# A change to a kernel

A Trainium2 kernel in raw Bass. Each change is traced through the code before it is run; then its result is given, and at the end why.

## The inputs

From the reference program:

~~~python
kernel_name = 'mk_conv_attn_hybrid_d2_conv_nhwc768_r4_7e7bc7'
~~~

The reference program's inputs, by name, type and shape:

~~~text
x: float32 [8, 32, 32, 192]
L0_conv_qkv_w: float32 [192, 576]
L0_conv_qkv_b: float32 [576]
L0_conv_proj_w: float32 [192, 192]
L0_conv_proj_b: float32 [192]
L0_conv_rel_pos_h: float32 [63, 16]
L0_conv_rel_pos_w: float32 [63, 16]
L1_attn_Wq: float32 [192, 192]
L1_attn_bq: float32 [192]
L1_attn_Wk: float32 [192, 192]
L1_attn_bk: float32 [192]
L1_attn_Wv: float32 [192, 192]
L1_attn_bv: float32 [192]
L1_ffn_W1: float32 [16, 192, 192]
L1_ffn_b1: float32 [16, 192]
L1_ffn_W2: float32 [16, 192, 192]
L1_ffn_b2: float32 [16, 192]
L1_ffn_Wg: float32 [16, 192]
L1_ffn_bg: float32 [16]
~~~

## The kernel

This version passes the check below. Parts that the changes do not touch are left out, as marked.

~~~python
from contextlib import ExitStack
import concourse.bass as bass
import numpy as np
from concourse import mybir
F32 = mybir.dt.float32
F16 = mybir.dt.float16
I32 = mybir.dt.int32
ALU = mybir.AluOpType
ACT = mybir.ActivationFunctionType
AX = mybir.AxisListType
P = 128
B, HI, WI, C = 8, 32, 32, 192
L = HI * WI
T = B * L
NH, HD = 12, 16
GH = 4
NG = NH // GH
STEPS = B * NG
CC = C // 2
KT = L // P
QH = L // 512
VW = 2 * HD
REL = HI + WI
PAIR = 2 * L
ROUNDS = T // PAIR
NCH = 3
GROUPS = 32
MAXSCALE = 64.0
E_N = 16
def make_identity(nc, pool, ident, done):
    nc.gpsimd.memset(ident[:, :], 0.0).then_inc(done, 1)
# ... lines 32 to 38 stand in the diff
    KR = RH + (8 if rel else 0)
    NA = 2 if rel else 1
    MR = 64
    BLK = QH * KT
    UNITS = GH * KT
    HALVES = 2 * UNITS
    PER_BLK = HALVES // BLK
    MAXBLK = BLK - 3
    EARLY = PER_BLK * (BLK - MAXBLK)
    ITERS = STEPS // 2
    with ExitStack() as ctx:
        def sb(n, shape, dt):
            return ctx.enter_context(nc.sbuf_tensor(f"{name}_{n}", shape, dt))
        def sem(n):
            return ctx.enter_context(nc.semaphore(f"{name}_{n}"))
# ... lines 54 to 83 stand in the diff
        exped = sem("exped")
        pvdone = sem("pvdone")
        ring_full = sem("ring_full")
        ring_free = sem("ring_free")
        maxed = sem("maxed")
# ... lines 89 to 91 left out
        stored = [sem(f"stored{i}") for i in range(QH)]
        TERMS = ((0, 0), (0, 1), (1, 0)) if rel else ((0, 0), (0, 1), (1, 0), (1, 1))
        NLOAD = ((NA + 1) * 3 + NA * 3 + 2) if rel else 2 * 4 + 2
        NLOADM = 2 * (2 + 2 + 3) if rel else 2 * 2 * 4
        NROW = NA
        CONSTS = 16 * 2 * (11 if rel else 1)
        NREL = 6
        SCORES, PVS, HALFS = 2 * BLK, BLK, QH
        def jobs_of(u, first, last):
            after = [[] for _ in range(BLK + 1)]
            for blk in range(BLK):
# ... lines 103 to 105 left out
            if not (last and u == 1):
                after[MAXBLK].insert(2, ("rows",))
            after[KT + 2].append(("back", 0, 0))
            if not (first and u == 0):
                after[2].append(("back", -1, 1))
            if last and u == 1:
                after[BLK].append(("back", 0, 1))
            return after
        FIRST = [("max", j, 0) for j in range(HALVES)] + [("rows",)] + [("max", j, 1) for j in range(EARLY)]
        PROLOGUE = len(FIRST)
        def number(first, last):
            at, out = 0, []
# ... lines 118 to 126 left out
        JOBS_LAST, _ = number(False, True)
# ... lines 128 to 154 left out
        def _(pool):
            def load_terms(s, buf, n):
                at = slice(HD * n, HD * n + HD)
                for c in range(NA):
                    pool.dma_start(A[buf][c][at, :, :], qk(s, TERMS[n][0], 0)).then_inc(loaded[buf], 16)
                pool.dma_start(K[buf][at, :, :], qk(s, TERMS[n][1], 1)).then_inc(loaded[buf], 16)
            def load_rel(s, buf, c, half):
                w, h = QR + WI * half, RH + 4 * half
                pool.dma_start(A[buf][c][w:w + WI, :, :], rel_w(s, half)).then_inc(loaded[buf], 16)
                if half == 0:
                    pool.dma_start(A[buf][c][RH:RH + 8, :, :], RLH[s, c].rearrange("i (k h) t -> (i k) h t", h=GH))\
                        .then_inc(loaded[buf], 16)
            def load_values(s, buf, part):
                x = slice(KT // 2 * part, KT // 2 * part + KT // 2)
                pool.dma_start(V[buf][:, x, :, :], VN[s][:, x, :, :]).then_inc(loaded[buf], 16)
            def load_max_terms(s, buf, r, n):
                of = slice(64 * r + HD * n, 64 * r + HD * n + HD)
                pool.dma_start(AM[buf][0][of, :, :], qk_pair(s, TERMS[n][0], 0, r)).then_inc(loadedm[buf], 16)
                pool.dma_start(KM[buf][of, :, :], qk_pair(s, TERMS[n][1], 1, r)).then_inc(loadedm[buf], 16)
            def load_max_rel(s, buf, r, half):
                am, at = AM[buf][half], 64 * r
                if half == 1:
                    pool.dma_start(am[at:at + HD, :, :], qk_pair(s, 0, 0, r)).then_inc(loadedm[buf], 16)
                pool.dma_start(am[at + HD:at + HD + WI, :, :],
                               RL[s, 0].rearrange("(k r p) t -> r k p t", p=2, r=2)[r]).then_inc(loadedm[buf], 16)
                pool.dma_start(am[at + HD + WI:at + 64, :, :],
                               RLH[s].rearrange("x i (k r p) t -> i r x k (p t)", p=2, r=2)[0, r, 4 * half:4 * half + 4])\
                    .then_inc(loadedm[buf], 16)
            def load_maxima(s, buf, blk):
                if rel:
                    if blk == 0:
                        load_max_terms(s, buf, 0, 0)
                        load_max_terms(s, buf, 1, 0)
                    elif blk < 5:
                        load_max_rel(s, buf, blk % 2, (blk - 1) // 2)
                elif blk < 8:
                    load_max_terms(s, buf, blk % 2, blk // 2)
            def load(s, buf, blk):
                if rel:
                    if blk in (5, 6, 7):
                        load_terms(s, buf, blk - 5)
                    elif blk in (8, 9, 10, 11):
                        load_rel(s, buf, blk % 2, (blk - 8) // 2)
                elif blk in (8, 9, 10, 11):
                    load_terms(s, buf, blk - 8)
# ... lines 200 to 211 stand in the diff
                    pool.wait_ge(pvdone, s * PVS + blk + 2)
                    nc.gpsimd.sem_inc(paced, 1)
                    if not last:
                        load_maxima(s + 2, u, blk)
                    load(s + 1, 1 - u, blk)
# ... lines 217 to 221 left out
        def _(sp):
            def row_of_maxima(buf, free):
                sp.wait_ge(ring_free, free)
                for c in range(NA):
                    sp.dma_start(A[buf][c][R:R + 1, :, :].rearrange("o h (t q) -> o (h t) q", q=P), MT[:, :])\
                      .then_inc(mrow, 16)
            def rel_rows(s, buf, blk):
                c, kt, qh = blk % 2, blk % KT, blk // KT
                sp.wait_ge(scores, s * SCORES + 2 * (blk - 2) + 2)
                cols = slice(512 * qh, 512 * qh + 512)
                sp.dma_start(A[buf][c][RH:RH + 8, :, cols],
                             RLH[s, kt].rearrange("i (k h) t -> (i k) h t", h=GH)[:, :, cols]).then_inc(relrow[c], 16)
            def store(s, qh, base, n):
                sp.wait_ge(ring_free, base + n + 4)
                sp.dma_start(OD[s][:, 4 * qh:4 * qh + 4, :],
                             OS[:, qh, :, :].rearrange("p (t h) d -> p t (h d)", t=4)).then_inc(stored[qh], 16)
            for qh in range(QH):
                nc.sync.sem_inc(stored[qh], 16)
# ... lines 240 to 264 stand in the diff
                more = not (last and u == 1)
                if early is not None and u == 0 and not first:
                    early.tokens(sp, (i - 1) * early.per, ROUNDS * PAIR // P - (ITERS - 2) * early.per if last else early.per)
                for blk in range(BLK):
                    if rel and blk % KT < KT - 2:
                        rel_rows(s, u, blk + 2)
                    if early is not None and first and blk % 5 == 3:
                        sp.wait_ge(pvdone, s * PVS + blk + 2)
                        early.weights(sp, u, blk // 5)
                    if early is not None and last and u == 0 and blk == 6:
                        for qh in range(QH):
                            sp.wait_ge(stored[qh], 16 + 16 * 2 * NG)
                    if early is not None and last and u == 0 and blk in range(6, 12):
                        sp.wait_ge(pvdone, s * PVS + blk + 2)
                        early.attn(sp, OD, blk - 6)
                    if blk == 4 and not (first and u == 0):
                        store(s - 1, 1, base, back_number(jobs, u, -1, 1))
                    if blk == KT + 4:
# ... lines 283 to 294 left out
            for qh in range(QH):
                sp.wait_ge(stored[qh], 16 * STEPS + 16)
        @block.tensor
        def _(pe):
            def job(jn, j, base, slot, free, buf, halves, rows):
                pe.wait_ge(ring_free, base + free)
                if j[0] == "max":
                    r, half, p, qt, _ = max_of(j[1])
                    b = (buf + j[2]) % 2
                    at = slice(64 * r, 64 * r + MR)
                    mm = nc.tensor.matmul(psR[:, slot, :], AM[b][half][at, p, P * qt:P * qt + P],
                                          KM[b][at, p, 512 * half:512 * half + 512], start=True, stop=True)
                elif j[0] == "rows":
                    pe.wait_ge(maxed, rows + 1)
# ... lines 309 to 332 left out
            def step(i, u, jobs, base, first, last, slot, free):
# ... lines 334 to 337 left out
                for blk in range(BLK):
                    kt, qh = blk % KT, blk // KT
                    if blk == MAXBLK and not last:
                        pe.wait_ge(loadedm[u], i * (16 * NLOADM) + 32 * NLOADM)
# ... lines 342 to 344 left out
                    def some(part):
                        for jn, j in part:
                            job(jn, j, base, slot(jn), free(jn), u, halves, s + 1)
                    def last_pv():
                        if blk >= 1:
                            pv(u, blk - 1, blks, halves)
                        elif not (first and u == 0):
                            pv(1 - u, BLK - 1, blks - BLK, halves - QH)
# ... lines 353 to 357 left out
                if last and u == 1:
                    pv(u, BLK - 1, blks, halves)
                    for jn, j in jobs[u][BLK]:
                        job(jn, j, base, slot(jn), free(jn), u, halves, s + 1)
            pe.wait_ge(const_done, 2)
            if rel:
                pe.wait_ge(const_km[0], 16 * 6)
            pe.wait_ge(loadedm[0], 16 * NLOADM)
            for n, j in enumerate(FIRST):
                if n == HALVES + 1:
                    pe.wait_ge(loadedm[1], 16 * NLOADM)
                    if rel:
                        pe.wait_ge(const_km[1], 16 * 6)
# ... lines 371 to 373 left out
                step(0, u, JOBS_FIRST, BASE0, True, False, lambda n: first_slot(BASE0 + n), lambda n: n + 1)
            with pe.Fori(1, ITERS - 1) as i:
                for u in range(2):
                    step(i, u, JOBS, base_of(i), False, False, slot_of, slot_free)
            for u in range(2):
# ... lines 379 to 384 stand in the diff
                act.wait_ge(pvdone, s * PVS + KT * (qh + 1) + 2)
                if before is not None:
                    act.wait_ge(ring_free, before + 4)
                nc.scalar.copy(OT[:, qh, :], psO[:, :]).then_inc(otc, 1)
            def step(i, u, first, last, before):
                s = 2 * i + u
                for n in range(2 * BLK):
                    blk, pair = n // 2, n % 2
# ... lines 393 to 395 left out
                    nc.scalar.activation(PT[:, blk % 2, 2 * pair:2 * pair + 2, :], psS[:, b0:b0 + 2, :], ACT.Exp,
                                         scale=scale).then_inc(exped, 1)
                    if n == 1 and not (first and u == 0):
                        copy_out(s - 1, 1, before(u - 1, 1))
                    if n == 2 * KT + 1:
# ... lines 401 to 427 left out
        def _(dve):
            nc.vector.sem_inc(pvdone, 2)
            nc.vector.sem_inc(ring_free, 3)
            def job(jn, j, base, slot, buf, steps):
                dve.wait_ge(ring_full, base + jn + 1)
                if j[0] == "max":
                    r, half, p, qt, unit = max_of(j[1])
                    mx = MX[(buf + j[2]) % 2]
                    nc.vector.tensor_reduce(mx[:, unit, half:half + 1], psR[:, slot, :], AX.X, ALU.max)\
                        .then_inc(ring_free, 1)
                    if j[1] == HALVES - 1:
                        dve.wait_ge(ring_free, base + jn + 4)
                        nc.vector.tensor_tensor(MC[:, :], mx[:, :, 0], mx[:, :, 1], ALU.max).then_inc(maxed, 1)
                elif j[0] == "rows":
                    if steps is not None:
                        dve.wait_ge(mrow, steps * (16 * NROW) + 16 * NROW)
                    nc.vector.tensor_scalar(MT[:, :], psR[0:UNITS, slot, 0:P], -1.0 / MAXSCALE, None, ALU.mult)\
                        .then_inc(ring_free, 1)
                else:
                    qh, half = j[2], steps * QH + j[1] * QH + j[2]
                    o = psR[:, slot, :].rearrange("p (x v) -> p x v", v=VW)
                    dve.wait_ge(ring_free, base + jn + 3)
                    nc.vector.reciprocal(RC[:, :, :], o[:, :, HD:HD + 1]).then_inc(recips, 1)
                    dve.wait_ge(recips, half + 1)
                    dve.wait_ge(stored[qh], steps * 16 + (16 * j[1] + 16))
                    nc.vector.tensor_tensor(OS[:, qh, :, :], o[:, :, 0:HD], RC[:, :, :].to_broadcast([P, 4 * GH, HD]),
                                            ALU.mult).then_inc(ring_free, 1)
            for n, j in enumerate(FIRST):
# ... lines 456 to 459 left out
                        job(jn, j, base, slot(jn), u, 2 * i + u)
            for u in range(2):
                step(0, u, JOBS_FIRST, BASE0, lambda n: first_slot(BASE0 + n))
            with dve.Fori(1, ITERS - 1) as i:
                for u in range(2):
# ... lines 465 to 471 stand in the diff
    EPS = 1e-5
    with ExitStack() as ctx:
        def sb(n, shape, dt=F32):
            return ctx.enter_context(nc.sbuf_tensor(f"{name}_{n}", shape, dt))
        def ps(n, shape):
            return ctx.enter_context(nc.psum_tensor(f"{name}_{n}", shape, F32))
        def sem(n):
# ... lines 479 to 490 stand in the diff
        psR = ps("psR", [P, 4, 512])
        PROJ = [psV[:, 0, :], psV[:, 1, :], psR[:, 0, :], psR[:, 1, :]]
        wload = sem("wload")
        preset = sem("preset")
        xload = sem("xload")
        xnorm = sem("xnorm")
        qps = sem("qps")
        qf = sem("qf")
        vps = sem("vps")
# ... lines 500 to 511 stand in the diff
            D = sb("between", [CC, 4])
            D2 = sb("spread", [CC, 4])
            GM = sb("gmean", [CC, 4])
# ... lines 515 to 522 stand in the diff
            q2 = sem("q2")
            XS = range(0, HI, RX)
            BANKS = ([(g, hw, x0, 64 * g) for hw in range(2) for x0 in XS for g in range(2)] +
                     [(2, hw, x0, 64 * hw) for x0 in XS for hw in range(2)])
            dchain = sem("dchain")
            DC = 7
            gps = sem("gps")
# ... lines 530 to 542 stand in the diff
            MV = sb("meanvar", [P, NT, 2])
            VE = sb("variance", [P, NT])
            HALF = sb("half", [P, NT])
            RS = sb("rstd", [P, NT])
            ident = sb("ident", [P, P])
            made = sem("made")
            oload = sem("oload")
            xb = sem("xb")
            otp = sem("otp")
            ots = sem("ots")
            pps = sem("pps")
            x2 = sem("x2")
# ... lines 555 to 561 stand in the diff
        def rel_views(g, half, hw, x0, bank):
            src = psR[:, bank, :].rearrange("p (b x y) -> p b x y", b=2, x=RX)
            dst = RH[g][half][:, hw, :].rearrange("p (b h w) -> p b h w", b=2, h=HI)
            if hw == 0:
                return [dst[:, b, x0:x0 + RX, :] for b in range(2)], [src[:, b] for b in range(2)]
            return ([dst[:, b, :, x0:x0 + RX] for b in range(2)],
                    [src[:, b].rearrange("p x y -> p y x") for b in range(2)])
        block = ctx.enter_context(nc.Block())
        @block.sync
        def _(sp):
            for dst, src in ((WQK, W["wqk"].rearrange("(c p) n -> p c n", p=CC)),
                             (WV, W["wv"].rearrange("(c p) n -> p c n", p=CC)),
                             (SC, CONST["sc"])):
                sp.dma_start(dst[:], src).then_inc(wload, 16)
            with nc.allow_non_contiguous_dma(reason="biases, once"):
                sp.dma_start(BQK[:, :], W["bqk"].rearrange("(m p) -> p m", p=P)).then_inc(wload, 16)
            for t in range(2):
                sp.dma_start(BV2[:, C * t:C * t + C], W["bv"].rearrange("(o n) -> o n", o=1).to_broadcast([P, C]))\
                  .then_inc(wload, 16)
            if first:
                sp.dma_start(G[:, :], CONST["group"]).then_inc(wload, 16)
                sp.wait_ge(preset, 3)
                for r in range(2):
                    for h in range(GH):
                        for hw in range(2):
                            row = 64 * r + HD * h
                            with nc.allow_non_contiguous_dma(reason="a small table, once"):
                                sp.dma_start(RT[row:row + HD, hw, :, h], W["relT"][hw]).then_inc(wload, 16)
            else:
                sp.dma_start(WP[:], W["proj_w"].rearrange("(c p) n -> p c n", p=CC)).then_inc(wload, 16)
                sp.dma_start(BP[:, :], W["proj_b"].rearrange("(o n) -> o n", o=1).to_broadcast([P, C]))\
                  .then_inc(wload, 16)
            nc.sync.sem_inc(qkst, 16)
            nc.sync.sem_inc(vst, 16)
            nc.sync.sem_inc(rst if first else x2st, 16)
            def store_half(j, m, half):
                sp.wait_ge((hi, lo)[half], j * NCH + m + 1 + half)
                nc.sync.sem_inc(gate, 1)
                for r in range(2):
                    kind, g = (2 * m + r) // NG, (2 * m + r) % NG
                    dst = QK.rearrange("(b g) i k c t -> b g i k c t", g=NG)[bass.ds(2 * j, 2), g, half, kind]
                    sp.dma_start(dst.rearrange("b c t -> c b t"), HL[half][64 * r:64 * r + 64, m, :]
                                 .rearrange("p (b t) -> p b t", b=2)).then_inc(qkst, 16)
            with sp.Fori(0, ROUNDS) as j:
                if not first:
                    for q in range(4):
                        sp.wait_ge(x2, j * NT + 4 * (q + 1) + 4)
                        nc.sync.sem_inc(gate, 1)
                        dst = X2[bass.ds(j * PAIR + q * 512, 512), :].rearrange("(t p) c -> p t c", p=P)
                        sp.dma_start(dst, X[:, 4 * q:4 * q + 4, :]).then_inc(x2st, 16)
                for m, half in ((0, 0), (0, 1), (1, 0), (1, 1), (2, 0)):
                    store_half(j, m, half)
                    if first and m == 1:
                        sp.dma_start(Q2[64:P, half, :], HL[half][0:64, 1, :]).then_inc(q2, 16)
                sp.wait_ge(vt, j * (NT // 2) + NT // 2 + 2)
                nc.sync.sem_inc(gate, 1)
                for b in range(2):
                    for g in range(NG):
                        sp.dma_start(VN[j * (2 * NG) + (b * NG + g)],
                                     VT[:, b * KT:b * KT + KT, GH * g:GH * g + GH, :]).then_inc(vst, 16)
                if first:
                    for g in range(NG):
                        sp.wait_ge(rlo, j * NR + (2 * NR // NG, NR)[g // 2] + 4)
                        nc.sync.sem_inc(gate, 1)
                        for half in range(2):
                            for b in range(2):
                                s = j * (2 * NG) + (b * NG + g)
                                sp.dma_start(RLH[s].rearrange("x i c t -> i x c t")[half],
                                             RH[g][half][:, 0, b * L:b * L + L]).then_inc(rst, 16)
                                sp.dma_start(RL[s, half], RH[g][half][:, 1, b * L:b * L + L]).then_inc(rst, 16)
                        if g == NG // 2:
# ... lines 633 to 644 stand in the diff
            if first:
                nc.gpsimd.memset(RT[:, :, :, :], 0.0).then_inc(preset, 1)
            else:
                make_identity(nc, pool, ident, made)
            pool.wait_ge(wload, NW)
            pool.wait_ge(preset, 3 if first else 2)
            with pool.Fori(0, ROUNDS) as j:
                if first:
                    pool.wait_ge(xnorm, j * PIECES + 1)
                    nc.gpsimd.sem_inc(gate, 1)
                    src = IN[:, bass.ds(j * PAIR, PAIR)].rearrange("(c p) t -> p c t", p=CC)
                    pool.dma_start(X[:, :, :], src).then_inc(xload, 16)
                    pool.wait_ge(dchain, j * DC + DC)
                    nc.gpsimd.tensor_tensor(RS[:, :], VE[:, :], HALF[:, :], ALU.pow).then_inc(rsq, 1)
                else:
                    pool.wait_ge(x2st, j * 64 + 16)
                    pool.wait_ge(xnorm, j * PIECES + 1)
                    nc.gpsimd.sem_inc(gate, 1)
                    for b in range(2):
                        for g in range(NG):
                            pool.dma_start(O[:, KT * b:KT * b + KT, GH * HD * g:GH * HD * g + GH * HD],
                                           ON[j * (2 * NG) + (b * NG + g)])\
                                .then_inc(oload, 16)
                    pool.dma_start(X[:, :, :], IN[bass.ds(j * PAIR, PAIR), :].rearrange("(t p) c -> p t c", p=P))\
                        .then_inc(xload, 16)
                    pool.wait_ge(xload, j * 16 + 16)
                    nc.gpsimd.tensor_tensor(X[:, :, :], X[:, :, :], BP[:, :].rearrange("p (o c) -> p o c", o=1)
                                            .to_broadcast([P, NT, C]), ALU.add).then_inc(xb, 1)
                    for q in range(NT // 4):
# ... lines 674 to 679 stand in the diff
            if first:
                pe.wait_ge(split, 2)
            else:
                pe.wait_ge(made, 2)
            def group_mean(n, j, src):
                pe.wait_ge(dchain, j * DC + (2, 6)[n])
                nc.tensor.matmul(psR[0:CC, n, 0:4], G[:, :], src, start=True, stop=True).then_inc(gps, 1)
            def turn_attn(i, j):
                if i == 0:
                    pe.wait_ge(oload, j * 96 + 96)
                    pe.wait_ge(qf, j * (4 * NCH) + 2)
                    pe.wait_ge(vt, j * (NT // 2) + 2)
                pe.wait_ge(ots, j * NT + i + 1)
                for c in range(2):
                    mm = nc.tensor.transpose(psQ[0:CC, i % 2, P * c:P * c + P], O[:, i, CC * c:CC * c + CC], ident[:, :])
# ... lines 695 to 701 left out
            def turn_x(i, j):
                pe.wait_ge(xm, j * NT + i + 1)
                if i >= 2:
                    pe.wait_ge(xnorm, j * NT + i)
                for c in range(2):
                    mm = nc.tensor.transpose(psR[0:CC, 2 + i % 2, P * c:P * c + P], XM[:, i, CC * c:CC * c + CC],
                                             ident[:, :])
                mm.then_inc(xtp, 1)
            def round_of(j, last):
# ... lines 711 to 722 left out
                for m in range(NCH):
                    for q in range(PAIR // 512):
                        if first and m == 0 and q % 2 == 0:
                            pe.wait_ge(xnorm, j * PIECES + (q + 3))
                        pe.wait_ge(qf, j * (4 * NCH) + (n + 1))
# ... lines 728 to 747 left out
                if first:
                    for n in range(0, NR, 2):
                        if n == 0:
                            pe.wait_ge(hi, j * NCH + 1)
                            pe.wait_ge(lo, j * NCH + 2)
                        if n == 2 * NR // NG:
                            pe.wait_ge(q2, j * 32 + 32)
                            pe.wait_ge(hi, j * NCH + 2)
                            pe.wait_ge(lo, j * NCH + 3)
# ... lines 757 to 783 left out
        def _(act):
            nc.scalar.sem_inc(qf, 2)
            act.wait_ge(wload, NW)
            if first:
                nc.scalar.copy(RTS[0][:, :, :, :], RT[:, :, :, :]).then_inc(split, 1)
# ... lines 789 to 791 left out
            with act.Fori(0, ROUNDS) as j:
# ... lines 793 to 808 left out
                act.wait_ge(lo, j * NCH + 1)
                if first:
                    act.wait_ge(rlo, j * NR + 4)
                for m in range(NCH + 1):
                    for q in range(PAIR // 512 if m < NCH else 0):
                        act.wait_ge(qps, j * (4 * NCH) + (n + 1))
                        nc.scalar.activation(QF[:, m, 512 * q:512 * q + 512], psQ[:, n % 2, :], ACT.Identity,
                                             bias=BQK[:, m:m + 1], scale=1.0).then_inc(qf, 1)
                        n += 1
                    if m == 1:
                        act.wait_ge(qkst, j * 192 + 16)
                    if m > 0:
                        act.wait_ge(qf, j * (4 * NCH) + (4 * m + 2))
                        nc.scalar.activation(HL[0][:, m - 1, :], QF[:, m - 1, :], ACT.Identity,
                                             scale=SC[:, m - 1:m]).then_inc(hi, 1)
                if first:
                    act.wait_ge(rst, j * 384 + 16)
# ... lines 826 to 832 left out
        def _(dve):
            nc.vector.memset(VT[:, :, :, :], 1.0).then_inc(preset, 1)
# ... lines 835 to 878 left out
            def residual_and_norm(j):
                dve.wait_ge(xb, j + 1)
                for q in range(NT // 4 + 1):
                    tiles = range(4 * q, 4 * q + 4)
                    at = j * (3 * NT // 4) + 3 * q
                    if q < NT // 4:
                        for t in tiles:
                            dve.wait_ge(pps, j * NT + (t + 1))
                            nc.vector.tensor_tensor(X[:, t, :], PROJ[t % 4][:, 0:C], X[:, t, :], ALU.add).then_inc(x2, 1)
# ... lines 888 to 891 left out
                        dve.wait_ge(st, at + 1)
# ... lines 893 to 896 left out
                        dve.wait_ge(st, at + 2)
                        nc.vector.tensor_scalar(VE[:, 4 * q:4 * q + 4], MV[:, 4 * q:4 * q + 4, 1], EPS, None, ALU.add)\
                            .then_inc(st, 1)
                    if q > 0:
                        dve.wait_ge(rsq, j * (NT // 4) + q)
                        for t in range(4 * q - 4, 4 * q):
                            nc.vector.tensor_scalar(XM[:, t, :], X[:, t, :], MV[:, t, 0:1], RS[:, t:t + 1],
                                                    ALU.subtract, ALU.mult).then_inc(xm, 1)
            def low_half(j, m, tokens=slice(0, PAIR)):
                dve.wait_ge(hi, j * NCH + m + 1)
                dve.wait_ge(qkst, j * 192 + 16)
                half = nc.vector.scalar_tensor_tensor(HL[1][:, m, tokens], QF[:, m, tokens], SC[:, m:m + 1],
# ... lines 909 to 913 left out
            def round_of(j, last):
# ... lines 915 to 922 left out
                dve.wait_ge(vst, j * 96 + 16)
                for n in range(NT // 2):
# ... lines 925 to 929 left out
                    nc.vector.tensor_tensor(
                        VT[:, 2 * n:2 * n + 2, :, 0:HD].rearrange("p t h d -> p (t h) d"),
                        psV[:, n % 2, 0:2 * C].rearrange("p (x d) -> p x d", d=HD),
                        BV2[:, :].rearrange("p (x d) -> p x d", d=HD), ALU.add).then_inc(vt, 1)
                if not first:
                    low_half(j, 1)
                else:
                    for n, (g, hw, x0, _) in enumerate(BANKS):
                        if n % 4 == 3 and n // 4 < PAIR // 512:
                            at = 512 * (n // 4)
# ... lines 940 to 942 left out
                        high, _ = rel_views(g, 0, hw, x0, n % 4)
# ... lines 944 to 961 left out
CM = C + 2
EMPTY = 1 << 20
def route(nc, name, early, ON, WG, BG, X3, SLOTS, TR, IXA):
    NT = PAIR // P
    EPS = 1e-5
    with ExitStack() as ctx:
        def sb(n, shape, dt=F32):
            return ctx.enter_context(nc.sbuf_tensor(f"{name}_{n}", shape, dt))
        def ps(n, shape):
            return ctx.enter_context(nc.psum_tensor(f"{name}_{n}", shape, F32))
        def sem(n):
            return ctx.enter_context(nc.semaphore(f"{name}_{n}"))
        XR = early.X
        Os = [early.O, sb("attn", [P, 2, NG, KT, GH * HD])]
        XT = sb("xT", [CC, 2, PAIR])
# ... lines 977 to 979 left out
        HALF = sb("half", [P, NT, 1])
# ... lines 981 to 997 left out
        TRI = sb("before", [P, P])
        ONE = sb("ones", [P, P])
        ident = sb("ident", [P, P])
# ... lines 1001 to 1022 left out
        oload = [early.ol, sem("oload")]
# ... lines 1024 to 1039 left out
        NM = 4
# ... lines 1041 to 1045 left out
        def _(sp):
# ... lines 1047 to 1052 left out
            sp.dma_start(BGs[:, :], BG.rearrange("(o n) -> o n", o=1).to_broadcast([P, E_N])).then_inc(wload, 16)
# ... lines 1054 to 1064 left out
            sp.wait_ge(x3st, ROUNDS * 16)
        @block.gpsimd
        def _(pool):
# ... lines 1068 to 1078 left out
            nc.gpsimd.iota(IDF[:, :], [[P, ROUNDS * NT]], base=0, channel_multiplier=1, **exact).then_inc(made, 1)
# ... lines 1080 to 1103 left out
            pool.wait_ge(scat, ROUNDS * 16 * NT)
# ... lines 1105 to 1108 left out
        def _(pe):
# ... lines 1110 to 1114 left out
            def logits(r):
                pe.wait_ge(x3, r + 1)
                for t in range(NT):
# ... lines 1118 to 1120 left out
                    for c in range(2):
                        at = 2 * P * (t % 2) + P * c
# ... lines 1123 to 1146 left out
            pe.wait_ge(ch, ROUNDS * CH)
# ... lines 1148 to 1151 left out
            nc.tensor.transpose(psC[0:1, 0:P], TL[:, :], ident[:, :]).then_inc(fin, 1)
            pe.wait_ge(fin, 19)
            nc.tensor.transpose(psK[:, 0:NTILE], SLF[:, :], ident[0:NTILE, 0:NTILE]).then_inc(fin, 1)
        @block.scalar
        def _(act):
# ... lines 1157 to 1165 left out
        def _(dve):
            dve.wait_ge(made, NMADE)
            dve.wait_ge(early.xl, early.XDONE)
            nc.vector.tensor_copy(IDI[:, :], IDF[:, :]).then_inc(ids, 1)
            def normalise(r):
                X, at = XR[:, tiles(r), :], r * NM
# ... lines 1172 to 1180 left out
                dve.wait_ge(nm, at + 1)
# ... lines 1182 to 1184 left out
                dve.wait_ge(nm, at + 2)
                if r >= 1:
                    dve.wait_ge(rsq, r)
                nc.vector.tensor_copy(X[:, :, C:C + 1], MV[:, :, 0:1]).then_inc(nm, 1)
                nc.vector.tensor_scalar(VE[:, :, :], MV[:, :, 1:2], EPS, None, ALU.add).then_inc(nm, 1)
            def choose(r):
# ... lines 1191 to 1195 left out
                X = XR[:, tiles(r), :]
# ... lines 1197 to 1237 left out
            def step(at, ins):
                ins.then_inc(fin, 1)
                dve.wait_ge(fin, at)
# ... lines 1241 to 1262 left out
def experts(nc, name, X3, W, wl, WDONE, TLs, IXA, OUT):
# ... lines 1264 to 1267 left out
    with ExitStack() as ctx:
        def sb(n, shape, dt=F32):
            return ctx.enter_context(nc.sbuf_tensor(f"{name}_{n}", shape, dt))
        def ps(n, shape):
            return ctx.enter_context(nc.psum_tensor(f"{name}_{n}", shape, F32))
        def sem(n):
            return ctx.enter_context(nc.semaphore(f"{name}_{n}"))
# ... lines 1275 to 1277 left out
        XM = sb("xm", [P, 2, C])
# ... lines 1279 to 1282 left out
        ident = sb("ident", [P, P])
# ... lines 1284 to 1292 left out
        xm = sem("xm")
# ... lines 1294 to 1304 left out
        def _(pool):
# ... lines 1306 to 1338 left out
        def _(pe):
# ... lines 1340 to 1351 left out
            for i in range(1):
                ex = [None] * UN
                for k in range(UN + 3):
                    n = i * UN
                    if k < UN:
                        pe.wait_ge(xm, n + (k + 1))
# ... lines 1358 to 1376 left out
        def _(act):
# ... lines 1378 to 1400 left out
        def _(dve):
# ... lines 1402 to 1405 left out
            for i in range(1):
                n = i * UN
                for k in range(UN + 4):
                    if k < UN:
# ... lines 1410 to 1412 left out
                        nc.vector.tensor_scalar(XM[:, p, :], XG[:, q, 0:C], XG[:, q, C:C + 1], XG[:, q, C + 1:CM],
                                                ALU.subtract, ALU.mult).then_inc(xm, 1)
                    if k >= 4:
                        m = k - 4
                        dve.wait_ge(yp, n + (m + 1 + 2))
# ... lines 1418 to 1423 stand in the diff
    WDONE = 16 * 6
    def __init__(self, nc, ctx, X2, weights):
        self.X = ctx.enter_context(nc.sbuf_tensor("f_x", [P, T // P, CM], F32))
        self.W = [ctx.enter_context(nc.sbuf_tensor(f"f_w{i}", [CC + 1, 2, E_N, C], F32)) for i in (1, 2)]
        self.O = ctx.enter_context(nc.sbuf_tensor("f_attn", [P, 2, NG, KT, GH * HD], F32))
        self.xl = ctx.enter_context(nc.semaphore("f_xl"))
        self.ol = ctx.enter_context(nc.semaphore("f_ol"))
        self.wl = ctx.enter_context(nc.semaphore("f_wl"))
        self.X2, self.given = X2, weights
    def tokens(self, sp, t0, n):
        sp.dma_start(self.X[:, bass.ds(t0, n), 0:C],
                     self.X2[bass.ds(t0 * P, n * P), :].rearrange("(t p) c -> p t c", p=P)).then_inc(self.xl, 16)
    def attn(self, sp, OD, n):
        sp.dma_start(self.O[:, n // NG, n % NG, :, :], OD[n]).then_inc(self.ol, 16)
    def weights(self, sp, i, part):
        w, (wt, bias) = self.W[i], self.given[i]
        if part < 2:
            sp.dma_start(w[0:CC, part], wt.rearrange("(c p) e n -> c p e n", p=CC)[part]).then_inc(self.wl, 16)
        else:
            sp.dma_start(w[CC:CC + 1, 1], bias.rearrange("(o e) n -> o e n", o=1)).then_inc(self.wl, 16)
def hybrid_block(nc, a, out):
    def dram(n, shape, dt=F32):
        return nc.dram_tensor(n, shape, dt, kind=DRAM_KIND).ap()
    QK1 = dram("qk1", (STEPS, 2, 2, GH * HD, L), F16)
    RL1 = dram("rel1", (STEPS, 2, P, L), F16)
    RLH1 = dram("relh1", (STEPS, KT, 2, 4 * GH, L), F16)
    VN1 = dram("v1", (STEPS, P, KT, GH, VW))
    O1 = dram("attn1", (STEPS, P, KT, GH * HD))
    X2 = dram("x2", (T, C))
    QK2 = dram("qk2", (STEPS, 2, 2, GH * HD, L), F16)
    VN2 = dram("v2", (STEPS, P, KT, GH, VW))
    O2 = dram("attn2", (STEPS, P, KT, GH * HD))
# ... lines 1456 to 1472 stand in the diff
def constants():
    t = np.arange(L)
    onehot = np.zeros((REL + 2, L), np.float16)
    onehot[t // WI, t] = 1
    onehot[HI + t % WI, t] = 1
    onehot[REL] = MAXSCALE
    c = np.arange(CC)
    n = C // GROUPS
    group = ((c[:, None] // n == c[None, :] // n) / n).astype(np.float32)
    rows = np.arange(NCH)[None, :] * P + np.arange(P)[:, None]
    sc1 = np.where(rows < C, 1.0, HD ** -0.5).astype(np.float32)
    return {"onehot": onehot, "group": group, "sc1": sc1, "sc2": np.ones((P, NCH), np.float32)}
def kernel(**inputs):
    import concourse.bacc as _bacc
    from concourse.bass_utils import run_bass_kernel_spmd as _run
    i = {k: np.asarray(v) for k, v in inputs.items()}
    x = i["x"].reshape(T, C)
    qkv_w, qkv_b = i["L0_conv_qkv_w"], i["L0_conv_qkv_b"]
    given = {
        "x": x, "xT": x.T,
        "c_wqk": qkv_w[:, :2 * C], "c_bqk": qkv_b[:2 * C], "c_wv": qkv_w[:, 2 * C:], "c_bv": qkv_b[2 * C:],
        "relT": np.stack([i["L0_conv_rel_pos_h"][::-1].T, i["L0_conv_rel_pos_w"][::-1].T]),
        "proj_w": i["L0_conv_proj_w"], "proj_b": i["L0_conv_proj_b"],
        "a_wqk": np.concatenate([i["L1_attn_Wq"], i["L1_attn_Wk"]], 1),
        "a_bqk": np.concatenate([i["L1_attn_bq"], i["L1_attn_bk"]]),
        "a_wv": i["L1_attn_Wv"], "a_bv": i["L1_attn_bv"],
# ... lines 1499 to 1513 left out
~~~

## The check

Each version is built for the chip and then run in the instruction-level simulator with its race detector on. The run must end, and the outputs must be finite and agree with the reference within bounds. A version can fail by a data race, a semaphore race, a deadlock, NaN or inf, wrong values, a read of memory that it has not written, or a refusal by the build. The simulator fills memory that was never written with NaN and refuses most reads of bytes that still belong to an earlier tile. The race detector takes semaphore waits and drains, with what follows from them, as order. Queue order serves between TensorE's matmuls and transposes, except in the row-tile case below; on another engine it does not order a compute instruction's write after an earlier compute instruction's read, whatever the distance. It also counts as data races, when nothing orders them, two engines on one PSUM bank and 32-partition quadrant, reads included; two matmuls from different row tiles of one tiling mode into one bank and quadrant; and two Pool instructions in which different Q7 cores both read or both write the same 16 partitions, the cores being counted from each operand's start partition. A wait on an engine's compute instruction covers its earlier compute instructions. Most reads of SBUF or PSUM bytes last written under another tensor's name are refused, padding included.

## Change 1, to the kernel above

~~~diff
--- before.py
+++ after.py
@@ -32,7 +32,7 @@
     pool.wait_ge(done, 1)
     nc.gpsimd.affine_select(out=ident[:, :], in_=ident[:, :], compare_op=ALU.not_equal, fill=1.0,
                             base=0, pattern=[[-1, P]], channel_multiplier=1).then_inc(done, 1)
-def attention(nc, name, rel, scale, QK, RL, RLH, VN, OD, onehot_dram, early=None):
+def attention(nc, name, rel, scale, QK, RL, RLH, VN, OD, onehot_dram, head, early=None):
     QR = (3 if rel else 4) * HD
     R = QR + (2 * WI if rel else 0)
     RH = R + 1
@@ -54,30 +54,27 @@
         if rel:
             A = [[sb(f"qrows{i}_{c}", [KR, GH, L], F16) for c in range(NA)] for i in range(2)]
             K = [sb(f"krows{i}", [KR, GH, L], F16) for i in range(2)]
-            AM = [[sb(f"qmax{i}_{h}", [P, 2, L], F16) for h in range(2)] for i in range(2)]
-            KM = [sb(f"kmax{i}", [P, 2, L], F16) for i in range(2)]
+            AM = [head.AM, [sb(f"qmax1_{h}", [P, 2, L], F16) for h in range(2)]]
         else:
             A = [[sb(f"qrows{i}", [KR, GH, L], F16)] for i in range(2)]
             K = [sb(f"krows{i}", [KR, GH, L], F16) for i in range(2)]
-            AM = [[sb(f"qmax{i}", [P, 2, L], F16)] * 2 for i in range(2)]
-            KM = [sb(f"kmax{i}", [P, 2, L], F16) for i in range(2)]
+            AM = [head.AM, [sb("qmax1", [P, 2, L], F16)] * 2]
+        KM = [head.KM, sb("kmax1", [P, 2, L], F16)]
         V = [sb(f"v{i}", [P, KT, GH, VW], F32) for i in range(2)]
         PT = sb("probs", [P, 2, GH, 512], F32)
-        MX = [sb(f"halfmax{i}", [P, UNITS, 2], F32) for i in range(2)]
-        MC = sb("rowmax", [P, UNITS], F32)
-        MT = sb("rowmaxT", [UNITS, P], F16)
+        MX = [head.MX, sb("halfmax1", [P, UNITS, 2], F32)]
+        MC, MT, ident = head.MC, head.MT, head.ident
         OT = sb("outT", [P, QH, 512], F32)
         RC = sb("recip", [P, 4 * GH, 1], F32)
         OS = sb("out", [P, QH, 4 * GH, HD], F32)
-        ident = sb("ident", [P, P], F32)
         psS = ctx.enter_context(nc.psum_tensor(f"{name}_psS", [P, 4, 512], F32))
         psR = ctx.enter_context(nc.psum_tensor(f"{name}_psR", [P, 3, 512], F32))
         psO = ctx.enter_context(nc.psum_tensor(f"{name}_psO", [P, 512], F32))
         const_done = sem("const_done")
         const_dma = sem("const_dma")
-        const_km = [sem(f"const_km{i}") for i in range(2)]
+        const_km = [head.const_km, sem("const_km1")]
         loaded = [sem(f"loaded{i}") for i in range(2)]
-        loadedm = [sem(f"loadedm{i}") for i in range(2)]
+        loadedm = [head.loadedm, sem("loadedm1")]
         relrow = [sem(f"relrow{c}") for c in range(2)]
         mrow = sem("mrow")
         scores = sem("scores")
@@ -200,12 +197,13 @@
                 if blk in (12, 13):
                     load_values(s, buf, blk - 12)
             make_identity(nc, pool, ident, const_done)
-            for blk in range(BLK):
-                load_maxima(0, 0, blk)
-            for blk in range(BLK):
+            for blk in range(12):
                 load(0, 0, blk)
             for blk in range(BLK):
                 load_maxima(1, 1, blk)
+            head.wait_projected(pool)
+            for blk in range(12, BLK):
+                load(0, 0, blk)
             pool.wait_ge(ring_free, HALVES + 4)
             def step(s, u, last):
                 for blk in range(BLK):
@@ -240,25 +238,24 @@
             def every(rows, n):
                 k, t = rows.shape
                 return rows.rearrange("k (o t) -> k o t", o=1).to_broadcast([k, n, t])
-            for i in range(2 if rel else 0):
-                for r in range(2):
-                    at = 64 * r + HD
-                    sp.dma_start(KM[i][at:at + WI, :, :], every(onehot_dram[HI:REL, :], 2)).then_inc(const_km[i], 16)
-                    for half in range(2):
-                        cols = slice(512 * half, 512 * half + 512)
-                        sp.dma_start(KM[i][at + WI:64 * r + 64, :, cols],
-                                     every(onehot_dram[16 * half:16 * half + 16, cols], 2)).then_inc(const_km[i], 16)
-            sp.wait_ge(loadedm[0], 16 * NLOADM)
+            for r in range(2 if rel else 0):
+                at = 64 * r + HD
+                sp.dma_start(KM[1][at:at + WI, :, :], every(onehot_dram[HI:REL, :], 2)).then_inc(const_km[1], 16)
+                for half in range(2):
+                    cols = slice(512 * half, 512 * half + 512)
+                    sp.dma_start(KM[1][at + WI:64 * r + 64, :, cols],
+                                 every(onehot_dram[16 * half:16 * half + 16, cols], 2)).then_inc(const_km[1], 16)
             for i in range(2):
                 if rel:
                     kh = bass.AP(onehot_dram.tensor, onehot_dram.offset, [[L, 4], [4 * L + P, KT], [1, P]])
                     for half in range(2):
                         w, h = QR + WI * half, RH + 4 * half
                         sp.dma_start(K[i][w:w + WI, :, :], every(onehot_dram[HI:REL, :], GH)).then_inc(const_dma, 16)
-                        for head in range(GH):
-                            sp.dma_start(K[i][h:h + 4, head, :].rearrange("k (x t) -> k x t", t=P), kh)\
+                        for hd in range(GH):
+                            sp.dma_start(K[i][h:h + 4, hd, :].rearrange("k (x t) -> k x t", t=P), kh)\
                               .then_inc(const_dma, 16)
                 sp.dma_start(K[i][R:R + 1, :, :], every(onehot_dram[REL:REL + 1, :], GH)).then_inc(const_dma, 16)
+            head.wait_projected(sp)
             row_of_maxima(0, HALVES + 4)
             def step(i, u, jobs, base, first, last):
                 s = 2 * i + u
@@ -379,6 +376,7 @@
                 step(ITERS - 1, u, JOBS_LAST, base_of(ITERS - 1), False, True, slot_of, slot_free)
         @block.scalar
         def _(act):
+            head.wait_projected(act)
             nc.scalar.sem_inc(exped, 2)
             nc.scalar.sem_inc(otc, 1)
             def copy_out(s, qh, before):
@@ -465,7 +463,7 @@
                     step(i, u, JOBS, base_of(i), slot_of)
             for u in range(2):
                 step(ITERS - 1, u, JOBS_LAST, base_of(ITERS - 1), slot_of)
-def project(nc, name, first, IN, W, CONST, QK, VN, RL=None, RLH=None, ON=None, X2=None):
+def project(nc, name, first, IN, W, CONST, QK, VN, head, RL=None, RLH=None, ON=None, X2=None):
     NT = PAIR // P
     assert NCH == 3
     RX = 8
@@ -479,12 +477,20 @@
             return ctx.enter_context(nc.semaphore(f"{name}_{n}"))
         XN = sb("xnT", [CC, 2, PAIR])
         QF = sb("qk", [P, NCH, PAIR])
+        if first:
+            X = sb("xT", [CC, 2, PAIR])
+        else:
+            O = sb("attn", [P, NT, C])
+            XM = sb("xm", [P, NT, C])
+        WQK = sb("wqk", [CC, 2, 2 * C])
+        WV = sb("wv", [CC, 2, C])
+        BV2 = sb("bv", [P, 2 * C])
+        if first:
+            RT = sb("relT", [P, 2, 2 * HI - 1, GH])
+            RTS = [sb(f"relThalf{i}", [P, 2, 2 * HI - 1, GH], F16) for i in range(2)]
         HL = [sb(f"half{i}", [P, NCH, PAIR], F16) for i in range(2)]
         VT = sb("v", [P, NT, NH, VW])
-        WQK = sb("wqk", [CC, 2, 2 * C])
-        WV = sb("wv", [CC, 2, C])
         BQK = sb("bqk", [P, NCH])
-        BV2 = sb("bv", [P, 2 * C])
         SC = sb("sc", [P, NCH])
         psQ = ps("psQ", [P, 2, 512])
         psV = ps("psV", [P, 2, 512])
@@ -500,12 +506,10 @@
         vt = sem("vt")
         hi = sem("hi")
         lo = sem("lo")
-        qkst = sem("qkst")
-        vst = sem("vst")
+        qkst, vst = head.qkst, head.vst
         rsq = sem("rsq")
         gate = sem("gate")
         if first:
-            X = sb("xT", [CC, 2, PAIR])
             G = sb("groupmean", [CC, CC])
             ST = sb("stats", [CC, 4, 2, 6])
             MV = sb("meanvar", [CC, 4, 2])
@@ -515,8 +519,6 @@
             VE = sb("variance", [CC, 4])
             HALF = sb("half", [CC, 4])
             RS = sb("rstd", [CC, 4])
-            RT = sb("relT", [P, 2, 2 * HI - 1, GH])
-            RTS = [sb(f"relThalf{i}", [P, 2, 2 * HI - 1, GH], F16) for i in range(2)]
             split = sem("split")
             RH = [[sb(f"rel{g}_{i}", [P, 2, PAIR], F16) for i in range(2)] for g in range(NG)]
             Q2 = sb("lastQueries", [P, 2, PAIR], F16)
@@ -530,13 +532,11 @@
             rps = sem("rps")
             rhi = sem("rhi")
             rlo = sem("rlo")
-            rst = sem("rst")
+            rst = head.xst
             NR = NG * 2 * (HI // RX)
         else:
-            O = sb("attn", [P, NT, C])
             X = sb("x", [P, NT, C])
             OTs = sb("attnT", [CC, 2, 2, P])
-            XM = sb("xm", [P, NT, C])
             WP = sb("wproj", [CC, 2, C])
             BP = sb("bproj", [P, C])
             ST = sb("stats", [P, NT, 6])
@@ -555,7 +555,7 @@
             st = sem("st")
             xm = sem("xm")
             xtp = sem("xtp")
-            x2st = sem("x2st")
+            x2st = head.xst
         LAG = 12
         PIECES = 4 if first else NT
         NW = 16 * (6 + (1 + 2 * GH * 2 if first else 2))
@@ -633,12 +633,6 @@
                             store_half(j, NCH - 1, 1)
                 else:
                     store_half(j, NCH - 1, 1)
-            sp.wait_ge(qkst, ROUNDS * 192 + 16)
-            sp.wait_ge(vst, ROUNDS * 96 + 16)
-            if first:
-                sp.wait_ge(rst, ROUNDS * 384 + 16)
-            else:
-                sp.wait_ge(x2st, ROUNDS * 64 + 16)
         @block.gpsimd
         def _(pool):
             nc.gpsimd.memset(HALF[:, :], -0.5).then_inc(preset, 1)
@@ -674,6 +668,7 @@
                         pool.wait_ge(st, j * (3 * NT // 4) + (3 * q + 3))
                         nc.gpsimd.tensor_tensor(RS[:, 4 * q:4 * q + 4], VE[:, 4 * q:4 * q + 4],
                                                 HALF[:, 4 * q:4 * q + 4], ALU.pow).then_inc(rsq, 1)
+            head.load(pool)
         @block.tensor
         def _(pe):
             pe.wait_ge(wload, NW)
@@ -1418,6 +1413,62 @@
                         dve.wait_ge(free, n + (m + 1))
                         nc.vector.tensor_tensor(Y[:, m % NB, :], psY[:, m % 2, 0:C], XG[:, m % NB, 0:C], ALU.add)\
                             .then_inc(ys, 1)
+class Head:
+    def __init__(self, nc, ctx, name, rel, QK, RL, RLH, onehot):
+        def sb(n, shape, dt):
+            return ctx.enter_context(nc.sbuf_tensor(f"{name}_{n}", shape, dt))
+        def sem(n):
+            return ctx.enter_context(nc.semaphore(f"{name}_{n}"))
+        self.rel, self.QK, self.RL, self.RLH, self.onehot = rel, QK, RL, RLH, onehot
+        self.AM = [sb(f"qmax0_{h}", [P, 2, L], F16) for h in range(2)] if rel else [sb("qmax0", [P, 2, L], F16)] * 2
+        self.KM = sb("kmax0", [P, 2, L], F16)
+        self.MX = sb("halfmax0", [P, GH * KT, 2], F32)
+        self.MC = sb("rowmax", [P, GH * KT], F32)
+        self.MT = sb("rowmaxT", [GH * KT, P], F16)
+        self.ident = sb("ident", [P, P], F32)
+        self.loadedm = sem("loadedm0")
+        self.const_km = sem("const_km0")
+        self.qkst, self.vst, self.xst = sem("qkst"), sem("vst"), sem("xst")
+        self.X_ROUND = 384 if rel else 64
+    def wait_projected(self, engine):
+        engine.wait_ge(self.qkst, ROUNDS * 192 + 16)
+        engine.wait_ge(self.vst, ROUNDS * 96 + 16)
+        engine.wait_ge(self.xst, ROUNDS * self.X_ROUND + 16)
+    def load(self, pool):
+        def pair(part, kind, r):
+            return self.QK[0, part, kind].rearrange("(r p d) t -> r d p t", p=2, r=2)[r]
+        def every(rows, n):
+            k, t = rows.shape
+            return rows.rearrange("k (o t) -> k o t", o=1).to_broadcast([k, n, t])
+        KM, onehot = self.KM, self.onehot
+        pool.wait_ge(self.qkst, 192 + 16)
+        pool.wait_ge(self.vst, 96 + 16)
+        if not self.rel:
+            for n, (a, k) in enumerate(((0, 0), (0, 1), (1, 0), (1, 1))):
+                for r in range(2):
+                    of = slice(64 * r + HD * n, 64 * r + HD * n + HD)
+                    pool.dma_start(self.AM[0][of, :, :], pair(a, 0, r)).then_inc(self.loadedm, 16)
+                    pool.dma_start(KM[of, :, :], pair(k, 1, r)).then_inc(self.loadedm, 16)
+            return
+        for r in range(2):
+            at = 64 * r + HD
+            pool.dma_start(KM[at:at + WI, :, :], every(onehot[HI:REL, :], 2)).then_inc(self.const_km, 16)
+            for half in range(2):
+                cols = slice(512 * half, 512 * half + 512)
+                pool.dma_start(KM[at + WI:64 * r + 64, :, cols], every(onehot[16 * half:16 * half + 16, cols], 2))\
+                    .then_inc(self.const_km, 16)
+        pool.wait_ge(self.xst, 384 + 16)
+        for r in range(2):
+            at = 64 * r
+            pool.dma_start(KM[at:at + HD, :, :], pair(0, 1, r)).then_inc(self.loadedm, 16)
+            for half in range(2):
+                am = self.AM[half]
+                pool.dma_start(am[at:at + HD, :, :], pair(0, 0, r)).then_inc(self.loadedm, 16)
+                pool.dma_start(am[at + HD:at + HD + WI, :, :],
+                               self.RL[0, 0].rearrange("(k r p) t -> r k p t", p=2, r=2)[r]).then_inc(self.loadedm, 16)
+                pool.dma_start(am[at + HD + WI:at + 64, :, :],
+                               self.RLH[0].rearrange("x i (k r p) t -> i r x k (p t)", p=2, r=2)
+                               [0, r, 4 * half:4 * half + 4]).then_inc(self.loadedm, 16)
 class Early:
     per = 6
     XDONE = 16 * (STEPS // 2 - 1)
@@ -1456,17 +1507,21 @@
     X3 = dram("x3", (T, CM))
     SLOTS = dram("slots", (LIST, 1), I32)
     const = {"group": a["group"], "sc": a["sc1"]}
-    project(nc, "p1", True, a["xT"], {"wqk": a["c_wqk"], "bqk": a["c_bqk"], "wv": a["c_wv"], "bv": a["c_bv"],
-                                      "relT": a["relT"]}, const, QK1, VN1, RL=RL1, RLH=RLH1)
-    attention(nc, "a1", True, 1.0, QK1, RL1, RLH1, VN1, O1, a["onehot"])
+    with ExitStack() as ctx:
+        head = Head(nc, ctx, "h1", True, QK1, RL1, RLH1, a["onehot"])
+        project(nc, "p1", True, a["xT"], {"wqk": a["c_wqk"], "bqk": a["c_bqk"], "wv": a["c_wv"], "bv": a["c_bv"],
+                                          "relT": a["relT"]}, const, QK1, VN1, head, RL=RL1, RLH=RLH1)
+        attention(nc, "a1", True, 1.0, QK1, RL1, RLH1, VN1, O1, a["onehot"], head)
     const = {"group": a["group"], "sc": a["sc2"]}
-    project(nc, "p2", False, a["x"], {"wqk": a["a_wqk"], "bqk": a["a_bqk"], "wv": a["a_wv"], "bv": a["a_bv"],
-                                      "proj_w": a["proj_w"], "proj_b": a["proj_b"]}, const, QK2, VN2, ON=O1, X2=X2)
     with ExitStack() as ctx:
+        head = Head(nc, ctx, "h2", False, QK2, None, None, a["onehot"])
+        project(nc, "p2", False, a["x"], {"wqk": a["a_wqk"], "bqk": a["a_bqk"], "wv": a["a_wv"], "bv": a["a_bv"],
+                                          "proj_w": a["proj_w"], "proj_b": a["proj_b"]}, const, QK2, VN2, head,
+                ON=O1, X2=X2)
         early = Early(nc, ctx, X2, ((a["w1"], a["b1"]), (a["w2"], a["b2"])))
         TR = ctx.enter_context(nc.sbuf_tensor("f_tileExpert", [1, P], I32))
         IXA = ctx.enter_context(nc.sbuf_tensor("f_slotsAll", [P, NTILE], I32))
-        attention(nc, "a2", False, 1.0 / float(np.sqrt(C)), QK2, None, None, VN2, O2, a["onehot"], early)
+        attention(nc, "a2", False, 1.0 / float(np.sqrt(C)), QK2, None, None, VN2, O2, a["onehot"], head, early)
         route(nc, "r", early, O2, a["wg"], a["bg"], X3, SLOTS, TR, IXA)
         experts(nc, "e", X3, early.W, early.wl, early.WDONE, TR, IXA, out)
 DRAM_KIND = "Internal"
~~~

### Trace

1. Hunks in order.
   - `attention` takes `head`. AM[0], KM[0], MX[0], MC, MT, ident, `const_km[0]` and `loadedm[0]` come from it.
   - Its pool prologue drops `load_maxima(0, 0, blk)`. It runs `load(0,0,0..11)` and `load_maxima(1,1,·)` before `head.wait_projected(pool)`, and blocks 12 to 15 after.
   - sp writes KM[1] and K constants, then calls `wait_projected(sp)`. act calls it first. pe and dve get no such line.
   - `project` moves X or O/XM, WQK, WV, BV2, RT and RTS below HL and VT. It takes qkst, vst and xst from head, loses its four final sp waits, and gains `head.load(pool)`.
   - `Head` is new. `hybrid_block` puts Head, project and attention in one stack; for layer 2, `Early`, TR and IXA are allocated between project and attention.

2. Load counts. For rel, `Head.load` issues per r one KM load and 2*3 AM loads, so 7*2 = 14 = NLOADM, and const_km gets 2*3 = 6, as pe's `16 * 6` asks. For non-rel, 4*2*2 = 16 = NLOADM. All destinations are 64*r plus rows inside 128 partitions: HD+WI+16 = 64 rows per r. Counts agree.

3. Does `wait_ge(qkst, 192 + 16)` cover round 0 only? The first HL write of round j follows `act.wait_ge(qkst, j * 192 + 16)`, so round 1 stores are issued after 208 is reached, and no later increment can fill the count. vst is guarded likewise by dve's `j * 96 + 16`, and rst by `j * 384 + 16` with 3*2*2*2 = 24 stores. In round 0 the DRAM steps 0 to 5 are written, and `head.load` and the pre-wait loads read only steps 0 and 1. The DRAM side is ordered.

4. With the final waits gone, the last round's stores can be in flight when project's block ends. What do they read? HL (qkst), VT (vst), RH (rst) or X in layer 2 (x2st). A DMA's completion is known only by its semaphore at the full count, as the Trainium skill says in DMA: Bandwidth & Descriptors; sp's later issues prove nothing. So every SBUF write in attention before `wait_projected` must miss these buffers.

5. Layer 1 layout, offsets from the end of Head, allocated upwards in order of declaration. Project: XN 16384, QF 24576, X 16384 to 57344; WQK 3072, WV 1536, BV2 1536 to 63488; RT 2016, RTS 2016 to about 67520. HL[0] is about 67520 to 79808, HL[1] about 79808 to 92096, and VT follows. Attention: A 4*8192 to 32768, K to 49152, AM[1] two of 4096 to 57344, KM[1] to 61440, V[0] to 65536, V[1] to 69632, PT 16384 to 86016, MX[1] 256 bytes to 86272. The pool and sp DMA writes before the wait go to A[0], K, AM[1] and KM[1], all under 61440. These miss HL. V[0] is loaded in blocks 12 and 13, after the wait.

6. What of dve? FIRST ends in `("max", j, 1) for j in range(EARLY)`, with PER_BLK = 64/16 = 4 and EARLY = 12. Such a job writes `MX[(buf + j[2]) % 2]` = MX[1] at 86016, inside HL[1], chunk m=1 (about 83904 to 88000). Its printed waits are `ring_full`, from pe's matmul, which waits on loadedm[1] and const_km[1]. Those loads are issued by pool and sp ahead of their `wait_projected`. No printed line ties this write to the last round's qkst. Lines 371 to 373 and 456 to 459 are left out, so this one stands as strongly suspected.

7. Layer 2 layout. Project: XN 16384, QF to 40960, O 12288 and XM 12288 to 65536, weights to 71680, HL to 96256, VT 96256 to 120832, then BQK, SC, and X from about 120.9K for 12288 bytes.
   After project is freed, Early starts at the same base: f_x 64*194*4 = 49664, two f_w of 24576 to 98816, f_attn 12288 to 111104, TR 512 to 111616, then IXA of NTILE*4 bytes. NTILE is at most 128, since `ident[0:NTILE, 0:NTILE]` is sliced from a [P, P] tile, so A[0] begins at 112128 at the latest. A[0] spans 8192 bytes, wholly or nearly wholly within VT below 120832.

8. Who writes A[0] first? `for blk in range(12): load(0, 0, blk)` runs `load_terms(s, buf, blk - 8)` for blk 8 to 11, on pool, into partitions 0 to 63 of A[0][0]. Pool's earlier waits on vst are only `96 + 16` in `head.load`; the final value is ROUNDS*96 + 16 = 400, with ROUNDS 8192/2048 = 4. The round 3 stores `VT[:, b*KT:...]` on sp bring vst from 304 to 400. No printed wait by another engine asks for more than 3*96+16 = 304 before `wait_projected`. Thus the write into A[0] and the sp DMA's read of VT are unordered. This uses printed lines only, apart from the upward stack placement.

9. sp in layer 2: K[0] starts near 128.3K and its row R = 64 is written before `head.wait_projected(sp)`. X lies at about 120.9K to 133.2K, and its round 3 X2 stores are awaited only by xst at 272. That is a second unordered pair, on partition 64.

10. Remaining places. Space in layer 2: head 9.1 KiB, early and small about 109.5 KiB, attention about 70 KiB; below 208 KiB. Layer 1 project: about 170 KiB plus 13 KiB. No refusal there. The rename `hd` keeps `head` intact. Q2's DMA is covered by pe's `q2` wait at j*32+32. act's first PT write follows its wait.

11. Weighing. Counts, DRAM order and the layer 1 DMA destinations hold. Removing the project-end waits leaves stores reading HL, VT and X under writes that precede `wait_projected`: dve's MX[1] in layer 1, pool's A[0] and K[0] and sp's K row in layer 2, where Early pushes attention up onto VT. No value error need show, but the detector should find an unordered read and write of the same SBUF bytes, most likely first with MX[1] over HL[1]. A data race is forecast.

Verdict before the run: it fails with a data race (chance of passing: 13 in 100).

### Result

The version failed with a data race.

~~~text
RaceCondition: Single-core race (core 0)
WRITE(a2_krows0) without proper synchronization with prior op READ(p2_x) that updates h2_xst to 256, but this WRITE only waited on h2_xst >= 208. Both are SDMA packets (numbered per (queue, engine) ring, over the whole run, in the order their producers registered them): prior is packets on HWDGE queue of SP (qSPDynamicHW) engines 0,1,2,3,4,5,6,7,8,9,10,11,12,13,14,15 (#687 on engine 0); current is packets on HWDGE queue of SP (qSPDynamicHW) engines 0,1,2,3 (#707 on engine 0): the two DMAs spray these bytes over their engines differently (or the simulator does not know which engine moves which  [cut]
Prior Instruction I-8287 :  SP DMACopy out=[dt.float32@x2_set:R[SP_tmp_8285][[192, 128], [24576, 4], [1, 192]], R64[SP_bcreg1_lo:SP_bcreg1_hi]] in=[dt.float32@p2_x_set+1536:[[3072, 128], [192, 4], [1, 192]], R64[SP_bcreg1_lo:SP_bcreg1_hi]] queue=qSPDynamicHW mode=Copy oob_is_err=True cce_op=AluOpType.bypass single_packet=False ant_dge_precooked=True  update:S[h2_xst]+=16
Current Instruction I-10125 :  SP DMACopy out=[dt.float16@a2_krows0_set+262144:[[4096, 1], [1024, 4], [1, 1024]]] in=[dt.float16@in_onehot_set+65536:[[1024, 1], [0, 4], [1, 1024]]] queue=qSPDynamicHW mode=Copy oob_is_err=True cce_op=AluOpType.bypass single_packet=False ant_dge_precooked=False  update:S[a2_const_dma]+=16
~~~

## Trying a fix

Step 9 found this: 256 is the prior READ(p2_x)'s h2_xst value, 208 what the K-row WRITE waited on, engines 0 to 3 against 0 to 15; the explanation is cut. Placing V and PT, untouched before `wait_projected`, below A and K also mends step 8's pair.

~~~diff
--- before.py
+++ after.py
@@ -57,10 +57,13 @@
             AM = [head.AM, [sb(f"qmax1_{h}", [P, 2, L], F16) for h in range(2)]]
         else:
+            V = [sb(f"v{i}", [P, KT, GH, VW], F32) for i in range(2)]
+            PT = sb("probs", [P, 2, GH, 512], F32)
             A = [[sb(f"qrows{i}", [KR, GH, L], F16)] for i in range(2)]
             K = [sb(f"krows{i}", [KR, GH, L], F16) for i in range(2)]
             AM = [head.AM, [sb("qmax1", [P, 2, L], F16)] * 2]
         KM = [head.KM, sb("kmax1", [P, 2, L], F16)]
-        V = [sb(f"v{i}", [P, KT, GH, VW], F32) for i in range(2)]
-        PT = sb("probs", [P, 2, GH, 512], F32)
+        if rel:
+            V = [sb(f"v{i}", [P, KT, GH, VW], F32) for i in range(2)]
+            PT = sb("probs", [P, 2, GH, 512], F32)
         MX = [head.MX, sb("halfmax1", [P, UNITS, 2], F32)]
         MC, MT, ident = head.MC, head.MT, head.ident
~~~

Layer 2's V and PT add 24576 bytes above at least 111616, so A and K begin past 136192, beyond X's end near 133.2K and VT's at 120832. Pool loads V and act writes PT only after their waits. Layer 1 and the space totals stay. Layer 1's MX[1] pair appears covered by the later Q2 DMA on SP's rings and pe's q2 wait. The remaining risk is a later hidden fault or a placement other than upward. Chance of passing: 84 in 100.

The patched version passed the check.

The run confirms that layer 2 passes with `V` and `PT` below `A` and `K`; the patched version was not run on a chip. It cures the reported pair, adds no wait and keeps the early loads. Step 8's `A[0]` pair moved clear in the same patch, so no run tested it alone. The cure rests on placement: a change in Early's sizes or in the order of allocation could bring the overlap back.

## Why change 1 failed

Before the change, sp's end-of-`project` wait `sp.wait_ge(x2st, ROUNDS * 64 + 16)` protected these bytes. A chip could be harmed too: the row may land before the store has read X. By DMA: Bandwidth & Descriptors in the Trainium skill nothing orders DMAs across the engines, so one queue does not order two DMAs that spread over different engines. A wait on the store's full count before the write, or other bytes for it, removes the race.

The trace in hindsight. The forecast was right, and step 9 holds.

Step 4's "sp's later issues prove nothing" is right of an issue, but a later packet's write on the same ring does come after an earlier packet's read. So its "must miss these buffers" is too strong: the patched version keeps MX[1] over HL[1] in layer 1 and passes. Step 6 is right that no printed line makes this write wait for the last round's qkst, but its suspicion of a race is false: pe waits for `const_km[1], 16 * 6` at n = HALVES + 1, and that orders the write after the reads of HL. sp issued those DMAs after the HL stores, with outer dimensions 32 and 16, so on 16 engines. In `project`, pe's wait for `q2, j * 32 + 32` gives the same order for chunk m=1.

Step 11's "most likely first with MX[1] over HL[1]" is false: the run reported layer 2. Its list of unordered writes is wrong about MX[1] for the same reason as step 6. Step 6 leaned on left-out lines. Step 8's A[0] over VT was not reported, since the run stopped at the first race.

To carry over. When a final wait on DMA stores moves from the end of one phase to a later point in the next, lay out the freed source buffers against every write issued before that point. Without a wait on an earlier SP DMA's own semaphore at its full count, take its read as finished only if a later DMA, waited for at its full count, uses the same queue and covers the same engines. A write that is itself a later DMA needs no wait for an earlier read where its packets for those bytes are on the same rings as the packets that read them.
